# A change to a kernel

A Trainium2 kernel in Tile for eight cores. Each change is traced through the code before it is run; then its result is given, and at the end why.

## The inputs

From the reference program:

~~~python
kernel_name = 'mk_adj_preln_d1_adj_r2_14d646'
~~~

The reference program's inputs, by name, type and shape, before any split over the cores:

~~~text
x: bfloat16 [2048, 256]
adj: bfloat16 [2048, 2048]
L0_gnn_W1: bfloat16 [256, 64]
L0_gnn_W2: bfloat16 [64, 64]
L0_gnn_W3: bfloat16 [256, 64]
L0_gnn_U1: bfloat16 [2, 256, 256]
L0_gnn_U2: bfloat16 [2, 256, 256]
L0_gnn_U3: bfloat16 [2, 256, 256]
L0_gnn_gamma: bfloat16 [256]
L0_gnn_beta: bfloat16 [256]
~~~

## The kernel

This version passes the check below.

~~~python
import concourse.bass as bass
from concourse import mybir
F32 = mybir.dt.float32
BF16 = mybir.dt.bfloat16
I16 = mybir.dt.int16
AF = mybir.ActivationFunctionType
OP = mybir.AluOpType
N, D, DA = 2048, 256, 64
EN = mybir.EngineType
NB = 11
EPS = 1e-5
SHIFT = 41.5
TOP = 0x5D6A
FIRST = TOP - 930
CACT = (896, N)
HW_ = 386
def input_shard_spec():
    return {"x": (("core_a", "core_b", "hbm"), None)}
def kernel(tc, ins, outs):
    nc = tc.nc
    x, adj = ins["x"], ins["adj"]
    W1, W2, W3 = ins["L0_gnn_W1"], ins["L0_gnn_W2"], ins["L0_gnn_W3"]
    U1, U2, U3 = ins["L0_gnn_U1"], ins["L0_gnn_U2"], ins["L0_gnn_U3"]
    gamma, beta = ins["L0_gnn_gamma"], ins["L0_gnn_beta"]
    out = outs[0]
    V, A, T, G, SY = nc.vector, nc.scalar, nc.tensor, nc.gpsimd, nc.sync
    with (
        tc.sbuf_pool(name="sb", bufs=1) as sb,
        tc.sbuf_pool(name="wk", bufs=2) as wk,
        tc.psum_pool(name="psL", bufs=3) as psL,
        tc.psum_pool(name="psf", bufs=2) as psf,
    ):
        x_sb = sb.tile([128, 2, D], BF16, name="x_sb")
        SY.dma_start(out=x_sb[:], in_=x.rearrange("(t p) f -> p t f", p=128))
        A.preload_act_table_set("natural_log_exp_and_others")
        W3s = sb.tile([128, 2, DA], BF16, name="W3s")
        W1s = sb.tile([128, 2, DA], BF16, name="W1s")
        W2s = sb.tile([DA, DA], BF16, name="W2s")
        A.dma_start(out=W3s[:], in_=W3.rearrange("(k p) f -> p k f", p=128))
        A.dma_start(out=W1s[:], in_=W1.rearrange("(k p) f -> p k f", p=128))
        A.dma_start(out=W2s[:], in_=W2[:, :])
        pid = SY.partition_id()
        adjr = sb.tile([128, 2, N], BF16, name="adjr")
        for t in range(2):
            SY.dma_start(out=adjr[:, t, :], in_=adj[bass.ds(pid * 256 + t * 128, 128), :])
        ones = sb.tile([128, 512], BF16, name="ones")
        V.memset(ones[:], 1.0)
        epst = sb.tile([128, 1], F32, name="epst")
        V.memset(epst[:], EPS)
        ident = sb.tile([128, 128], BF16, name="ident")
        G.affine_select(
            out=ident[:], in_=ones[:, 0:128], pattern=[[-1, 128]], compare_op=OP.is_equal,
            fill=0.0, base=0, channel_multiplier=1,
        )
        posI64 = sb.tile([128, 128], BF16, name="posI64")
        V.tensor_scalar(out=posI64[:], in0=ident[:], scalar1=64.0, scalar2=None, op0=OP.mult)
        negI64 = sb.tile([128, 128], BF16, name="negI64")
        V.tensor_scalar(out=negI64[:], in0=ident[:], scalar1=-64.0, scalar2=None, op0=OP.mult)
        delta = sb.tile([128, NB, 2], F32, name="delta")
        for b in range(NB):
            G.memset(delta[:, b, 0:1], -float(1 << (b - 1)) if b else -1.0)
            G.memset(delta[:, b, 1:2], float(1 << (b - 1)) if b else 0.0)
        first_code = sb.tile([128, 1], I16, name="first_code")
        G.memset(first_code[:], FIRST)
        HB = sb.tile([128, 2, HW_], BF16, name="HB")
        HG = sb.tile([128, 8, 2, HW_], BF16, name="HG")
        VB = sb.tile([128, 2, 258], BF16, name="VB")
        VG = sb.tile([128, 8, 2, 258], BF16, name="VG")
        PG = sb.tile([128, 8, 2, 512], BF16, name="PG")
        KG = [[sb.tile([128, 8, 128], BF16, name=f"KG{s}{t}") for t in range(2)] for s in range(2)]
        OG = sb.tile([128, 8, 2, D], BF16, name="OG")
        Pown = sb.tile([128, 2, 512], BF16, name="Pown")
        oown = sb.tile([128, 2, D], BF16, name="oown")
        G.memset(HB[:, :, 384:386], 1.0)
        G.memset(VB[:, :, 256:258], 1.0)
        with tc.collective(
            replica_groups=[list(range(8))],
            shared_outs=[HG[:], VG[:], PG[:], OG[:]] + [KG[s][t][t * 64 : t * 64 + 64] for s in range(2) for t in range(2)],
            sems=9,
        ) as cc:
            sK00, sK01, sH, sP, sK10, sK11, sV, sO0, sO1 = cc.sems
            def send(dst, src, sem, pat):
                inc = cc.remote_dma_broadcast_einops(dst, src, remote_sem=sem, repeat=pat)
                cc.wait_inc(sem, inc, acquire=[dst])
            def rstd_of(mv, name):
                n = mv.shape[1]
                ln = wk.tile([128, n], F32, name=f"ln{name}")
                A.activation(out=ln[:], in_=mv[:, :, 1], func=AF.Ln, bias=epst[:], scale=1.0)
                r = wk.tile([128, n], F32, name=f"rstd{name}")
                A.activation(out=r[:], in_=ln[:], func=AF.Exp, scale=-0.5)
                return r
            order = tc.manual_schedule(engines={EN.PE, EN.DVE, EN.Activation, EN.Pool})
            order.__enter__()
            warm = psL.tile([128, 512], F32, name="L", tag="L")
            for n in range(8):
                T.matmul(out=warm[:], lhsT=ones[:, 0:128], rhs=ones[:], start=True, stop=True)
            st = wk.tile([128, 2, 6], F32, name="stx")
            mv = wk.tile([128, 2, 2], F32, name="mvx")
            xn = sb.tile([128, 2, D], BF16, name="xn")
            hT = sb.tile([128, 2, D], BF16, name="hT")
            Kown = [sb.tile([128, 128], BF16, name=f"Kown{s}") for s in range(2)]
            def send_keys(s, t, sem):
                hs = slice(t * 64, t * 64 + 64)
                send(KG[s][t][hs], Kown[s][hs, :], sem, "R p f -> S p R f")
            rstd, pt = [None] * 2, [None] * 2
            for t in range(2):
                V.bn_stats(out=st[:, t, :], in_=x_sb[:, t, :])
                V.bn_aggr(out=mv[:, t, :], in_=st[:, t, :])
                rstd[t] = rstd_of(mv[:, t : t + 1, :], f"x{t}")
            for t in range(2):
                V.tensor_scalar(out=xn[:, t, :], in0=x_sb[:, t, :], scalar1=mv[:, t, 0:1], scalar2=rstd[t][:],
                                op0=OP.subtract, op1=OP.mult)
                pt[t] = psf.tile([128, 2, 128], BF16, name="f", tag="f")
                for k in range(2):
                    T.transpose(out=pt[t][:, k, :], in_=xn[:, t, k * 128 : k * 128 + 128], identity=ident[:])
            for t in range(2):
                if t == 0:
                    V.tensor_scalar(out=hT[:, :, 0:128], in0=pt[t][:], scalar1=0.0, scalar2=None, op0=OP.max)
                else:
                    A.activation(out=hT[:, :, 128:256], in_=pt[t][:], func=AF.Relu)
            ST = sb.tile([128, 16, 256], BF16, name="ST")
            def transpose_adj(t, g, copy, pool=psf, tag="f"):
                pt = pool.tile([128, 4, 128], BF16, name=tag, tag=tag)
                for a in range(4):
                    T.transpose(out=pt[:, a, :], in_=adjr[:, t, (g * 4 + a) * 128 : (g * 4 + a) * 128 + 128], identity=ident[:])
                copy(out=ST[:, g * 4 : g * 4 + 4, t * 128 : t * 128 + 128], in_=pt[:])
            for t, copy in enumerate((V.tensor_copy, A.copy)):
                kp = psf.tile([128, 128], F32, name="f", tag="f")
                for k in range(2):
                    T.matmul(out=kp[t * 64 : t * 64 + 64, :], lhsT=W3s[:, k, :], rhs=hT[:, k, t * 128 : t * 128 + 128],
                             start=(k == 0), stop=(k == 1))
                copy(out=Kown[0][t * 64 : t * 64 + 64, :], in_=kp[t * 64 : t * 64 + 64, :])
                send_keys(0, t, (sK00, sK01)[t])
            qp = psL.tile([64, 256], F32, name="L", tag="L")
            for k in range(2):
                T.matmul(out=qp[:], lhsT=W1s[:, k, :], rhs=hT[:, k, :], start=(k == 0), stop=(k == 1))
            q1 = sb.tile([64, 256], BF16, name="q1")
            A.copy(out=q1[:], in_=qp[:])
            transpose_adj(0, 0, V.tensor_copy)
            V.tensor_scalar(out=HB[:, :, 0:256], in0=xn[:], scalar1=0.0, scalar2=None, op0=OP.max)
            qp2 = psL.tile([128, 256], F32, name="L", tag="L")
            for c in range(2):
                T.matmul(out=qp2[c * 64 : c * 64 + 64, :], lhsT=W2s[:], rhs=q1[:], start=True, stop=True)
            Q = [sb.tile([128, 256], BF16, name=f"Q{s}") for s in range(2)]
            A.copy(out=Q[0][:], in_=qp2[:])
            transpose_adj(0, 1, A.copy, psL, "L")
            transpose_adj(0, 2, V.tensor_copy)
            pr = psL.tile([128, 2, 2, 64], BF16, name="L", tag="L")
            T.transpose(out=pr[:, 0, :, :].rearrange("p a b -> p (a b)"), in_=Kown[0][:], identity=ident[:])
            for t in range(2):
                T.transpose(out=pr[:, 1, t, :], in_=Q[0][0:64, t * 128 : t * 128 + 128], identity=ident[0:64, 0:64])
            for q in range(2):
                V.tensor_copy(out=HB[:, :, 256 + q * 64 : 320 + q * 64], in_=pr[:, q, :, :])
            send(HG[:], HB[:], sH, "R p t f -> S p R t f")
            transpose_adj(0, 3, V.tensor_copy)
            adjc = sb.tile([128, 16, 256], BF16, name="adjc")
            G.tensor_copy(out=adjc[0:1, 0, 0:1], in_=KG[0][0][0:1, 0, 0:1])
            gate = SY.dma_start(out=adjc[:], in_=adj[:, bass.ds(pid * 256, 256)].rearrange("(j p) f -> p j f", p=128))
            Ucat = sb.tile([128, 2, 1024], BF16, name="Ucat")
            U3s = sb.tile([128, 2, 2, D], BF16, name="U3s")
            gam = sb.tile([128, D], BF16, name="gam")
            bet = sb.tile([128, D], BF16, name="bet")
            with tc.issue_after(gate.ins):
                for s in range(2):
                    for u, U in enumerate((U1, U2)):
                        SY.dma_start(
                            out=Ucat[:, :, s * 512 + u * 256 : s * 512 + u * 256 + 256],
                            in_=U[s].rearrange("(k p) f -> p k f", p=128),
                        )
                    SY.dma_start(out=U3s[:, :, s, :], in_=U3[s].rearrange("(k p) f -> p k f", p=128))
                SY.dma_start(out=gam[:], in_=gamma[None, :].broadcast_to([128, D]))
                SY.dma_start(out=bet[:], in_=beta[None, :].broadcast_to([128, D]))
            class Row:
                def __init__(r, s, it):
                    r.s, r.it, r.nm, r.L, r.bias = s, it, f"{s}{it}", {}, {}
                    r.neg = wk.tile([128, 2], F32, name=f"neg{it}")
                    r.ca = CACT[it]
                def logits(r, c):
                    t = r.L[c] = psL.tile([128, 2, 512], F32, name="L", tag="L")
                    for q in range(2):
                        T.matmul(out=t[:, q, :],
                                 lhsT=Q[r.s][c * 64 : c * 64 + 64, r.it * 128 : r.it * 128 + 128],
                                 rhs=KG[r.s][c][c * 64 : c * 64 + 64, q * 4 : q * 4 + 4, :].rearrange("p a b -> p (a b)"),
                                 start=True, stop=True)
                def rowmax(r, c):
                    neg = r.neg[:, c : c + 1]
                    V.tensor_reduce(out=neg, in_=r.L[c][:].rearrange("p a b -> p (a b)"), axis=mybir.AxisListType.X,
                                    op=OP.max, negate=True)
                    r.bias[c] = wk.tile([128, 1], F32, name=f"bias{c}{r.it}")
                    if c == 0:
                        V.tensor_scalar(out=r.bias[0][:], in0=neg, scalar1=SHIFT, scalar2=None, op0=OP.add)
                    else:
                        V.tensor_scalar(out=r.bias[1][:], in0=neg, scalar1=SHIFT, scalar2=r.bias[0][:], op0=OP.add, op1=OP.min)
                def exp(r, c):
                    if c == 0:
                        r.P = wk.tile([128, N], BF16, name=f"P{r.it}")
                        r.S = wk.tile([128, 3], F32, name=f"S{r.it}")
                        cuts = [0, 1024] if r.ca == N else [0, r.ca, 1024]
                    else:
                        cuts = [1024, N]
                        r.fac = wk.tile([128, 1], F32, name=f"fac{r.it}")
                        A.activation(out=r.fac[:], in_=r.bias[0][:], func=AF.Exp, bias=r.bias[1][:], scale=-1.0)
                    L = r.L[c][:].rearrange("p a b -> p (a b)")
                    for n, (lo, hi) in enumerate(zip(cuts, cuts[1:])):
                        A.activation(out=r.P[:, lo:hi], in_=L[:, lo - c * 1024 : hi - c * 1024], func=AF.Exp, bias=r.bias[c][:],
                                     scale=1.0, accum_out=r.S[:, c * 2 + n : c * 2 + n + 1])
                def rescale(r):
                    V.tensor_scalar(out=r.P[:, 0:1024], in0=r.P[:, 0:1024], scalar1=r.fac[:], scalar2=None, op0=OP.mult)
                    n = 1 if r.ca == N else 2
                    G.tensor_scalar(out=r.S[:, 0:n], in0=r.S[:, 0:n], scalar1=r.fac[:], scalar2=None, op0=OP.mult)
                def start(r):
                    r.code, r.t = first_code[:], first_code[:].bitcast(BF16)
                def constant(r):
                    S = r.S
                    tot = wk.tile([128, 1], F32, name=f"tot{r.it}")
                    r.init = wk.tile([128, 1], F32, name=f"init{r.it}")
                    if r.ca == N:
                        V.tensor_scalar(out=r.init[:], in0=S[:, 0:1], scalar1=S[:, 2:3], scalar2=6.4, op0=OP.add, op1=OP.mult)
                    else:
                        V.tensor_scalar(out=tot[:], in0=S[:, 1:2], scalar1=S[:, 2:3], scalar2=-57.6, op0=OP.add, op1=OP.mult)
                        V.scalar_tensor_tensor(out=r.init[:], in0=S[:, 0:1], scalar=6.4, in1=tot[:], op0=OP.mult, op1=OP.add)
                def bounds(r, b):
                    r.ab = wk.tile([128, 2], F32, name=f"ab{r.it}")
                    G.tensor_tensor(out=r.ab[:], in0=r.code.broadcast_to([128, 2]), in1=delta[:, b, :], op=OP.add)
                def relu(r):
                    r.g = wk.tile([128, 1], F32, name=f"g{r.it}")
                    ju = wk.tile([128, r.ca], BF16, name=f"ju{r.it}")
                    A.activation(out=ju[:], in_=r.P[:, 0 : r.ca], func=AF.Relu, bias=r.t, scale=-1.0, accum_out=r.g[:])
                def u(r):
                    r.f = psf.tile([128, 64], F32, name="f", tag="f")
                    if r.ca < N:
                        u = wk.tile([128, N - r.ca], BF16, name=f"u{r.it}")
                        V.tensor_scalar(out=u[:], in0=r.P[:, r.ca : N], scalar1=r.t, scalar2=None, op0=OP.max)
                        for c in range((N - r.ca) // 64):
                            T.matmul(out=r.f[:], lhsT=posI64[:], rhs=u[:, c * 64 : c * 64 + 64], start=(c == 0), stop=False)
                def v(r, q=0, nq=1):
                    if q == 0:
                        r.vt = wk.tile([128, N], BF16, name=f"v{r.it}")
                    w = N // nq
                    sl = slice(q * w, q * w + w)
                    V.tensor_scalar(out=r.vt[:, sl], in0=r.P[:, sl], scalar1=r.t, scalar2=r.t, op0=OP.is_lt, op1=OP.mult)
                    for c in range(q * w // 64, (q + 1) * w // 64):
                        T.matmul(out=r.f[:], lhsT=negI64[:], rhs=r.vt[:, c * 64 : c * 64 + 64],
                                 start=(r.ca == N and c == 0), stop=(c == 31))
                def red(r):
                    jr = wk.tile([128, 64], BF16, name=f"jr{r.it}")
                    r.d = wk.tile([128, 1], F32, name=f"d{r.it}")
                    V.tensor_scalar(out=jr[:], in0=r.f[:], scalar1=r.g[:], scalar2=r.init[:], op0=OP.add, op1=OP.add, accum_out=r.d[:])
                def clip(r, last=False):
                    nxt = wk.tile([128, 1], I16, name=f"code{r.it}")
                    if r.it == 0 or last:
                        V.scalar_tensor_tensor(out=nxt[:], in0=r.d[:], scalar=r.ab[:, 1:2], in1=r.ab[:, 0:1], op0=OP.min, op1=OP.max)
                    else:
                        G.tensor_scalar(out=nxt[:], in0=r.d[:], scalar1=r.ab[:, 1:2], scalar2=r.ab[:, 0:1], op0=OP.min, op1=OP.max)
                    r.code, r.t = nxt[:], nxt[:].bitcast(BF16)
                def mask(r, q, nq):
                    if q == 0:
                        r.m = wk.tile([128, N], BF16, name="m")
                        r.wT = sb.tile([128, 16, 128], BF16, name=f"wT{r.nm}")
                        r.pt = {}
                    w = N // nq
                    sl = slice(q * w, q * w + w)
                    V.tensor_scalar(out=r.m[:, sl], in0=r.P[:, sl], scalar1=r.t, scalar2=None, op0=OP.is_ge)
                def keep(r, g, ng, e=V):
                    w = N // ng
                    sl = slice(g * w, g * w + w)
                    e.tensor_tensor(out=r.m[:, sl], in0=r.m[:, sl], in1=r.P[:, sl], op=OP.mult)
                def turn(r, g, ng):
                    n = 16 // ng
                    pt = r.pt[g] = psL.tile([128, n, 128], BF16, name="L", tag="L")
                    for a in range(n):
                        T.transpose(out=pt[:, a, :], in_=r.m[:, (g * n + a) * 128 : (g * n + a) * 128 + 128], identity=ident[:])
                def store(r, g, ng, copy):
                    n = 16 // ng
                    copy(out=r.wT[:, g * n : g * n + n, :], in_=r.pt[g][:])
                def apply(r, acc, rhs, g):
                    for jt in range(g * 4, g * 4 + 4):
                        T.matmul(out=acc[:], lhsT=r.wT[:, jt, :], rhs=rhs(jt), start=(jt == 0), stop=(jt == 15))
            fill = []
            late = {V: [], A: [], G: []}
            def flush(e):
                work, late[e] = late[e], []
                for w in work:
                    w()
            def use(budget):
                while fill and budget > 0:
                    cost, work = fill.pop(0)
                    work()
                    budget -= cost
            def drain():
                while fill:
                    use(0.1)
                    flush(A)
                    flush(V)
                    flush(G)
            def search(a, b, per_round, first):
                for k in range(NB):
                    a.bounds(NB - 1 - k)
                    a.relu()
                    if k:
                        flush(A)
                    a.u()
                    if k == 0:
                        b.exp(1)
                    a.v(0, 2)
                    if k == 0:
                        b.rescale()
                    if k >= 1:
                        b.red()
                        b.clip()
                        flush(G)
                    a.v(1, 2)
                    flush(V)
                    if k == 0:
                        a.constant()
                        b.start()
                    b.bounds(NB - 1 - k)
                    b.relu()
                    b.u()
                    b.v()
                    use(first if k < 2 else per_round)
                    if k == 0:
                        b.constant()
                    a.red()
                    a.clip()
                flush(A)
                flush(V)
                flush(G)
                a.mask(0, 1)
                use(0.5)
                a.keep(3, 4, G)
                b.red()
                a.keep(0, 4)
                a.turn(0, 4)
                b.clip(True)
                a.keep(1, 4)
                use(0.2)
                a.turn(1, 4)
                a.keep(2, 4)
                a.turn(2, 4)
                use(0.2)
                a.turn(3, 4)
                for g in range(4):
                    a.store(g, 4, A.copy)
                for q in range(2):
                    b.mask(q, 2)
                    if q == 0:
                        b.keep(1, 4, G)
                        b.keep(0, 4)
                    else:
                        b.keep(2, 4)
                        b.keep(3, 4)
            def close(a, b, apply):
                for g in range(4):
                    apply(a, g)
                    b.turn(g, 4)
                b.store(0, 4, A.copy)
                b.store(1, 4, A.copy)
                b.store(2, 4, A.copy)
            rc = sb.tile([128, 2, 2], F32, name="rc")
            def sums(q, src, t):
                def work():
                    if t == 0:
                        acc["sum"] = psL.tile([128, 2], F32, name="L", tag="L")
                    sc = acc["sum"]
                    for jt in range(16):
                        T.matmul(out=sc[:, t : t + 1], lhsT=src[:, jt, t * 128 : t * 128 + 128],
                                 rhs=ones[:, 0:1], start=(jt == 0), stop=(jt == 15))
                    if t == 1:
                        late[A].append(lambda: A.copy(out=rc[:, q, :], in_=sc[:]))
                        if q == 1:
                            late[A].append(lambda: late[V].append(inverse))
                return work
            def inverse():
                V.tensor_scalar(out=rc[:], in0=rc[:], scalar1=1.0, scalar2=1e-12, op0=OP.add, op1=OP.max)
                V.reciprocal(out=rc[:], in_=rc[:])
            def begin(a, b, hooks):
                a.logits(0)
                hooks[0]()
                a.logits(1)
                hooks[1]()
                b.logits(0)
                hooks[2]()
                a.rowmax(0)
                a.exp(0)
                hooks[3]()
                b.logits(1)
                a.rowmax(1)
                a.exp(1)
                hooks[4]()
                b.rowmax(0)
                b.exp(0)
                hooks[5]()
                a.rescale()
                b.rowmax(1)
                a.start()
            Y = sb.tile([128, 2, D], F32, name="Y")
            base = [HB[:, t, 0:256] for t in range(2)]
            def add_part(t, psum, scale):
                part = wk.tile([128, D], F32, name="part", tag="part", bufs=4)
                if scale is None:
                    A.copy(out=part[:], in_=psum)
                else:
                    A.mul(out=part[:], in_=psum, mul=scale)
                def add():
                    G.tensor_tensor(out=Y[:, t, :], in0=base[t], in1=part[:], op=OP.add)
                    base[t] = Y[:, t, :]
                late[G].append(add)
            GT = sb.tile([128, 2, 256], BF16, name="GT")
            acc = {}
            def gt(k, n, pool, tag):
                def work():
                    if n == 0:
                        acc[k] = pool.tile([128, 256], F32, name=tag, tag=tag)
                    gp = acc[k]
                    if n < 8:
                        for jt in range(n * 2, n * 2 + 2):
                            T.matmul(out=gp[:], lhsT=HG[:, jt // 2, jt % 2, k * 128 : k * 128 + 128], rhs=ST[:, jt, :],
                                     start=(jt == 0), stop=False)
                        return
                    for t in range(2):
                        T.matmul(out=gp[:, t * 128 : t * 128 + 128], lhsT=HB[:, t, k * 128 : k * 128 + 128], rhs=ident[:],
                                 start=False, stop=(t == 1))
                    late[A].append(lambda: A.copy(out=GT[:, k, :], in_=gp[:]))
                return work
            def prod(t, half, pool=psL, tag="L"):
                def work():
                    pp = pool.tile([128, 512], F32, name=tag, tag=tag)
                    for k in range(2):
                        T.matmul(out=pp[:], lhsT=GT[:, k, t * 128 : t * 128 + 128],
                                 rhs=Ucat[:, k, half * 512 : half * 512 + 512], start=(k == 0), stop=(k == 1))
                    if pool is psf:
                        evac(pp)
                    else:
                        late[A].append(lambda: evac(pp))
                def evac(pp):
                    for q in range(2):
                        if half:
                            A.mul(out=Pown[:, t, q * 256 : q * 256 + 256], in_=pp[:, q * 256 : q * 256 + 256], mul=rc[:, q, t : t + 1])
                        else:
                            add_part(t, pp[:, q * 256 : q * 256 + 256], rc[:, q, t : t + 1])
                return work
            rows = [Row(0, 0), Row(0, 1)]
            a, b = rows
            def adj_late(g):
                return lambda: transpose_adj(1, g, A.copy)
            idle = lambda: None
            begin(a, b, (adj_late(0), adj_late(1), idle, adj_late(2), adj_late(3), idle))
            for n in range(5):
                gt(0, n, psL, "L")()
            for k in range(2):
                for n in range(0 if k else 5, 9):
                    fill.append((0.27, gt(k, n, psL, "L")))
            for q, src in enumerate((ST, adjc)):
                for t in range(2):
                    fill.append((0.27 + 10 * q * t, sums(q, src, t)))
            for t in range(2):
                fill.append((0.53, prod(t, 1)))
            KK = sb.tile([128, 2, 2, 64], BF16, name="KK")
            rden = sb.tile([128, 2], F32, name="rden")
            KQ = {}
            def kq(r, *gs):
                if 0 in gs:
                    KQ[r.it] = psf.tile([128, 129], F32, name="f", tag="f")
                for g in gs:
                    r.apply(KQ[r.it], lambda jt: HG[:, jt % 8, jt // 8, 256:385], g)
            def kq_recip(r):
                V.reciprocal(out=rden[:, r.it : r.it + 1], in_=KQ[r.it][:, 128:129])
            def kq_scale(r, *engines):
                it, acc_ = r.it, KQ[r.it]
                for q, e in enumerate(engines):
                    src, dst, by = acc_[:, q * 64 : q * 64 + 64], KK[:, it, q, :], rden[:, it : it + 1]
                    if e is A:
                        A.mul(out=dst, in_=src, mul=by)
                    else:
                        V.tensor_scalar(out=dst, in0=src, scalar1=by, scalar2=None, op0=OP.mult)
            def kq_turn(r):
                it = r.it
                hs = slice(it * 64, it * 64 + 64)
                pk = psf.tile([128, 2, 128], BF16, name="f", tag="f")
                T.transpose(out=pk[hs, 0, :], in_=KK[:, it, 0, :], identity=ident[:])
                V.tensor_copy(out=Kown[1][hs, :], in_=pk[hs, 0, :])
                send_keys(1, it, (sK10, sK11)[it])
                for c in range(2):
                    T.transpose(out=pk[c * 64 : c * 64 + 64, 1, :], in_=KK[:, it, 1, :], identity=ident[:])
                A.copy(out=Q[1][:, it * 128 : it * 128 + 128], in_=pk[:, 1, :])
            XT = sb.tile([128, 2, 2, 128], BF16, name="XT")
            XA = {}
            def xa_part(r, g, pool, tag):
                it = r.it
                if g == 0:
                    XA[it] = pool.tile([128, 2, 128], F32, name=tag, tag=tag)
                k = g // 2
                for jt in range(g % 2 * 8, g % 2 * 8 + 8):
                    T.matmul(out=XA[it][:, k, :], lhsT=HG[:, jt % 8, jt // 8, k * 128 : k * 128 + 128],
                             rhs=r.wT[:, jt, :], start=(jt == 0), stop=(jt == 15))
            def xa_store(r):
                A.copy(out=XT[:, r.it, :, :], in_=XA[r.it][:])
            def prod_v(r, pool, tag):
                it = r.it
                vp = pool.tile([128, 512], F32, name=tag, tag=tag)
                for k in range(2):
                    T.matmul(out=vp[:], lhsT=XT[:, it, k, :], rhs=U3s[:, k, :, :].rearrange("p a b -> p (a b)"),
                             start=(k == 0), stop=(k == 1))
                def evac():
                    A.mul(out=VB[:, it, 0:256], in_=vp[:, 256:512], mul=rden[:, it : it + 1])
                    if it == 1:
                        send(VG[:], VB[:], sV, "R p t f -> S p R t f")
                    add_part(it, vp[:, 0:256], rden[:, it : it + 1])
                if pool is psf:
                    evac()
                else:
                    late[A].append(evac)
            search(a, b, 0.53, 0.8)
            drain()
            close(a, b, kq)
            kq_recip(a)
            kq_scale(a, A, A)
            b.store(3, 4, V.tensor_copy)
            kq(b, 0, 1)
            kq_turn(a)
            kq(b, 2, 3)
            kq_recip(b)
            kq_scale(b, V, A)
            kq_turn(b)
            send(PG[:], Pown[:], sP, "R p t f -> S p R t f")
            xa_part(a, 0, psf, "f")
            prev, rows = rows, [Row(1, 0), Row(1, 1)]
            a, b = rows
            def xa_parts(r, *gs):
                def work():
                    for g in gs:
                        xa_part(r, g, psf, "f")
                return work
            def xa_rest():
                xa_store(prev[0])
                xa_parts(prev[1], 0, 1, 2, 3)()
            def second(t, jt):
                def work():
                    if jt == 0:
                        acc[t] = psL.tile([128, 512], F32, name="L", tag="L")
                    zp = acc[t]
                    T.matmul(out=zp[:], lhsT=ST[:, jt, t * 128 : t * 128 + 128], rhs=PG[:, jt // 2, jt % 2, :],
                             start=(jt == 0), stop=(jt == 15))
                    if jt == 15:
                        late[A].append(lambda: evac(zp))
                def evac(zp):
                    for q in range(2):
                        add_part(t, zp[:, q * 256 : q * 256 + 256], rc[:, q, t : t + 1])
                return work
            def own(t, q):
                def add():
                    part = wk.tile([128, D], F32, name="part", tag="part", bufs=4)
                    G.tensor_scalar(out=part[:], in0=Pown[:, t, q * 256 : q * 256 + 256], scalar1=rc[:, q, t : t + 1],
                                    scalar2=None, op0=OP.mult)
                    G.tensor_tensor(out=Y[:, t, :], in0=base[t], in1=part[:], op=OP.add)
                    base[t] = Y[:, t, :]
                return lambda: late[G].append(add)
            for jt in range(16):
                fill.append((0.27, second(0, jt)))
            for t in range(2):
                fill.append((0.53, prod(t, 0)))
            for t in range(2):
                for q in range(2):
                    fill.append((0.0, own(t, q)))
                    for jt in range(4):
                        fill.append((0.27, second(1, (t * 2 + q) * 4 + jt)))
            for r in prev:
                fill.insert(16 + r.it, (0.53, lambda r=r: prod_v(r, psL, "L")))
            begin(a, b, (xa_parts(prev[0], 1), idle, xa_parts(prev[0], 2), idle, lambda: (xa_parts(prev[0], 3)(), xa_rest()),
                         lambda: xa_store(prev[1])))
            use(2.0)
            xb = sb.tile([128, 2, D], F32, name="xb")
            for t in range(2):
                G.tensor_tensor(out=xb[:, t, :], in0=x_sb[:, t, :], in1=bet[:], op=OP.add)
            def finish(r):
                it = r.it
                av = AV[it]
                rd = wk.tile([128, 1], F32, name="rd")
                V.reciprocal(out=rd[:], in_=av[:, 256:257])
                Y2 = r.Y2 = wk.tile([128, D], F32, name="Y2")
                V.scalar_tensor_tensor(out=Y2[:], in0=av[:, 0:256], scalar=rd[:], in1=Y[:, it, :], op0=OP.mult, op1=OP.add)
                sty = wk.tile([128, 1, 6], F32, name="sty")
                r.mv = wk.tile([128, 1, 2], F32, name="mvy")
                V.bn_stats(out=sty[:, 0, :], in_=Y2[:])
                V.bn_aggr(out=r.mv[:, 0, :], in_=sty[:, 0, :])
                r.rs = rstd_of(r.mv, "y")
            def emit(r):
                it = r.it
                yn = wk.tile([128, D], F32, name="yn")
                V.scalar_tensor_tensor(out=yn[:], in0=r.Y2[:], scalar=r.mv[:, 0, 0:1], in1=gam[:], op0=OP.subtract, op1=OP.mult)
                V.scalar_tensor_tensor(out=oown[:, it, :], in0=yn[:], scalar=r.rs[:], in1=xb[:, it, :], op0=OP.mult, op1=OP.add)
                send(OG[:, :, it, :], oown[:, it, :], (sO0, sO1)[it], "R p f -> S p R f")
            AV = {}
            def av(r, *gs):
                if 0 in gs:
                    AV[r.it] = psf.tile([128, 257], F32, name="f", tag="f")
                for g in gs:
                    r.apply(AV[r.it], lambda jt: VG[:, jt % 8, jt // 8, 0:257], g)
            search(a, b, 0.53, 0.8)
            drain()
            close(a, b, av)
            b.store(3, 4, A.copy)
            av(b, 0, 1, 2, 3)
            finish(a)
            emit(a)
            finish(b)
            emit(b)
            order.__exit__(None, None, None)
        for t in range(2):
            for q, e in enumerate((SY, A)):
                e.dma_start(out=out[q * 1024 : q * 1024 + 1024, :].rearrange("(r t p) f -> p r t f", r=4, t=2)[:, :, t, :],
                            in_=OG[:, q * 4 : q * 4 + 4, t, :])
~~~

## The check

Each version is built for the chip and then run in the instruction-level simulator with its race detector on. The run must end, and the outputs must be finite and agree with the reference within bounds. A version can fail by a data race, a semaphore race, a deadlock, NaN or inf, wrong values, a read of memory that it has not written, or a refusal by the build. The simulator fills memory that was never written with NaN and refuses most reads of bytes that still belong to an earlier tile. Tile gives a tile its slot at its first write; tiles of one tag take their slots in the order in which the code first writes them, while other ready work may be reordered; a deadlock over slots is found when the kernel is built. The race detector takes semaphore waits and drains, with what follows from them, as order. Queue order serves between TensorE's matmuls and transposes, except in the row-tile case below; on another engine it does not order a compute instruction's write after an earlier compute instruction's read, whatever the distance. It also counts as data races, when nothing orders them, two engines on one PSUM bank and 32-partition quadrant, reads included; two matmuls from different row tiles of one tiling mode into one bank and quadrant; and two Pool instructions in which different Q7 cores both read or both write the same 16 partitions, the cores being counted from each operand's start partition. A wait on an engine's compute instruction covers its earlier compute instructions. Most reads of SBUF or PSUM bytes last written under another tensor's name are refused, padding included.

## Change 1, to the kernel above

~~~diff
--- before.py
+++ after.py
@@ -12,8 +12,8 @@
 SHIFT = 41.5
 TOP = 0x5D6A
 FIRST = TOP - 930
-CACT = (896, N)
-HW_ = 386
+CACT = (1024, N)
+HW_ = 130
 def input_shard_spec():
     return {"x": (("core_a", "core_b", "hbm"), None)}
 def kernel(tc, ins, outs):
@@ -62,8 +62,10 @@
             G.memset(delta[:, b, 1:2], float(1 << (b - 1)) if b else 0.0)
         first_code = sb.tile([128, 1], I16, name="first_code")
         G.memset(first_code[:], FIRST)
-        HB = sb.tile([128, 2, HW_], BF16, name="HB")
-        HG = sb.tile([128, 8, 2, HW_], BF16, name="HG")
+        HB = sb.tile([128, 2, D], BF16, name="HB")
+        HG = sb.tile([128, 8, 2, D], BF16, name="HG")
+        RB = sb.tile([128, 2, HW_], BF16, name="RB")
+        RG = sb.tile([128, 8, 2, HW_], BF16, name="RG")
         VB = sb.tile([128, 2, 258], BF16, name="VB")
         VG = sb.tile([128, 8, 2, 258], BF16, name="VG")
         PG = sb.tile([128, 8, 2, 512], BF16, name="PG")
@@ -71,14 +73,14 @@
         OG = sb.tile([128, 8, 2, D], BF16, name="OG")
         Pown = sb.tile([128, 2, 512], BF16, name="Pown")
         oown = sb.tile([128, 2, D], BF16, name="oown")
-        G.memset(HB[:, :, 384:386], 1.0)
+        G.memset(RB[:, :, 128:130], 1.0)
         G.memset(VB[:, :, 256:258], 1.0)
         with tc.collective(
             replica_groups=[list(range(8))],
-            shared_outs=[HG[:], VG[:], PG[:], OG[:]] + [KG[s][t][t * 64 : t * 64 + 64] for s in range(2) for t in range(2)],
-            sems=9,
+            shared_outs=[HG[:], RG[:], VG[:], PG[:], OG[:]] + [KG[s][t][t * 64 : t * 64 + 64] for s in range(2) for t in range(2)],
+            sems=10,
         ) as cc:
-            sK00, sK01, sH, sP, sK10, sK11, sV, sO0, sO1 = cc.sems
+            sK00, sK01, sH, sR, sP, sK10, sK11, sV, sO0, sO1 = cc.sems
             def send(dst, src, sem, pat):
                 inc = cc.remote_dma_broadcast_einops(dst, src, remote_sem=sem, repeat=pat)
                 cc.wait_inc(sem, inc, acquire=[dst])
@@ -124,6 +126,7 @@
                 for a in range(4):
                     T.transpose(out=pt[:, a, :], in_=adjr[:, t, (g * 4 + a) * 128 : (g * 4 + a) * 128 + 128], identity=ident[:])
                 copy(out=ST[:, g * 4 : g * 4 + 4, t * 128 : t * 128 + 128], in_=pt[:])
+            G.tensor_scalar(out=HB[:], in0=xn[:], scalar1=0.0, scalar2=None, op0=OP.max)
             for t, copy in enumerate((V.tensor_copy, A.copy)):
                 kp = psf.tile([128, 128], F32, name="f", tag="f")
                 for k in range(2):
@@ -131,13 +134,13 @@
                              start=(k == 0), stop=(k == 1))
                 copy(out=Kown[0][t * 64 : t * 64 + 64, :], in_=kp[t * 64 : t * 64 + 64, :])
                 send_keys(0, t, (sK00, sK01)[t])
+            send(HG[:], HB[:], sH, "R p t f -> S p R t f")
             qp = psL.tile([64, 256], F32, name="L", tag="L")
             for k in range(2):
                 T.matmul(out=qp[:], lhsT=W1s[:, k, :], rhs=hT[:, k, :], start=(k == 0), stop=(k == 1))
             q1 = sb.tile([64, 256], BF16, name="q1")
             A.copy(out=q1[:], in_=qp[:])
             transpose_adj(0, 0, V.tensor_copy)
-            V.tensor_scalar(out=HB[:, :, 0:256], in0=xn[:], scalar1=0.0, scalar2=None, op0=OP.max)
             qp2 = psL.tile([128, 256], F32, name="L", tag="L")
             for c in range(2):
                 T.matmul(out=qp2[c * 64 : c * 64 + 64, :], lhsT=W2s[:], rhs=q1[:], start=True, stop=True)
@@ -150,8 +153,8 @@
             for t in range(2):
                 T.transpose(out=pr[:, 1, t, :], in_=Q[0][0:64, t * 128 : t * 128 + 128], identity=ident[0:64, 0:64])
             for q in range(2):
-                V.tensor_copy(out=HB[:, :, 256 + q * 64 : 320 + q * 64], in_=pr[:, q, :, :])
-            send(HG[:], HB[:], sH, "R p t f -> S p R t f")
+                V.tensor_copy(out=RB[:, :, q * 64 : 64 + q * 64], in_=pr[:, q, :, :])
+            send(RG[:], RB[:], sR, "R p t f -> S p R t f")
             transpose_adj(0, 3, V.tensor_copy)
             adjc = sb.tile([128, 16, 256], BF16, name="adjc")
             G.tensor_copy(out=adjc[0:1, 0, 0:1], in_=KG[0][0][0:1, 0, 0:1])
@@ -194,30 +197,26 @@
                 def exp(r, c):
                     if c == 0:
                         r.P = wk.tile([128, N], BF16, name=f"P{r.it}")
-                        r.S = wk.tile([128, 3], F32, name=f"S{r.it}")
-                        cuts = [0, 1024] if r.ca == N else [0, r.ca, 1024]
+                        r.S = wk.tile([128, 2], F32, name=f"S{r.it}")
                     else:
-                        cuts = [1024, N]
                         r.fac = wk.tile([128, 1], F32, name=f"fac{r.it}")
                         A.activation(out=r.fac[:], in_=r.bias[0][:], func=AF.Exp, bias=r.bias[1][:], scale=-1.0)
                     L = r.L[c][:].rearrange("p a b -> p (a b)")
-                    for n, (lo, hi) in enumerate(zip(cuts, cuts[1:])):
-                        A.activation(out=r.P[:, lo:hi], in_=L[:, lo - c * 1024 : hi - c * 1024], func=AF.Exp, bias=r.bias[c][:],
-                                     scale=1.0, accum_out=r.S[:, c * 2 + n : c * 2 + n + 1])
+                    A.activation(out=r.P[:, c * 1024 : c * 1024 + 1024], in_=L, func=AF.Exp, bias=r.bias[c][:], scale=1.0,
+                                 accum_out=r.S[:, c : c + 1])
                 def rescale(r):
                     V.tensor_scalar(out=r.P[:, 0:1024], in0=r.P[:, 0:1024], scalar1=r.fac[:], scalar2=None, op0=OP.mult)
-                    n = 1 if r.ca == N else 2
-                    G.tensor_scalar(out=r.S[:, 0:n], in0=r.S[:, 0:n], scalar1=r.fac[:], scalar2=None, op0=OP.mult)
+                    G.tensor_scalar(out=r.S[:, 0:1], in0=r.S[:, 0:1], scalar1=r.fac[:], scalar2=None, op0=OP.mult)
                 def start(r):
                     r.code, r.t = first_code[:], first_code[:].bitcast(BF16)
                 def constant(r):
                     S = r.S
-                    tot = wk.tile([128, 1], F32, name=f"tot{r.it}")
                     r.init = wk.tile([128, 1], F32, name=f"init{r.it}")
                     if r.ca == N:
-                        V.tensor_scalar(out=r.init[:], in0=S[:, 0:1], scalar1=S[:, 2:3], scalar2=6.4, op0=OP.add, op1=OP.mult)
+                        V.tensor_scalar(out=r.init[:], in0=S[:, 0:1], scalar1=S[:, 1:2], scalar2=6.4, op0=OP.add, op1=OP.mult)
                     else:
-                        V.tensor_scalar(out=tot[:], in0=S[:, 1:2], scalar1=S[:, 2:3], scalar2=-57.6, op0=OP.add, op1=OP.mult)
+                        tot = wk.tile([128, 1], F32, name=f"tot{r.it}")
+                        V.tensor_scalar(out=tot[:], in0=S[:, 1:2], scalar1=-57.6, scalar2=None, op0=OP.mult)
                         V.scalar_tensor_tensor(out=r.init[:], in0=S[:, 0:1], scalar=6.4, in1=tot[:], op0=OP.mult, op1=OP.add)
                 def bounds(r, b):
                     r.ab = wk.tile([128, 2], F32, name=f"ab{r.it}")
@@ -293,7 +292,7 @@
                     flush(A)
                     flush(V)
                     flush(G)
-            def search(a, b, per_round, first):
+            def search(a, b, budget):
                 for k in range(NB):
                     a.bounds(NB - 1 - k)
                     a.relu()
@@ -302,6 +301,7 @@
                     a.u()
                     if k == 0:
                         b.exp(1)
+                        flush(A)
                     a.v(0, 2)
                     if k == 0:
                         b.rescale()
@@ -318,7 +318,7 @@
                     b.relu()
                     b.u()
                     b.v()
-                    use(first if k < 2 else per_round)
+                    use(budget[k])
                     if k == 0:
                         b.constant()
                     a.red()
@@ -395,7 +395,7 @@
                 b.rowmax(1)
                 a.start()
             Y = sb.tile([128, 2, D], F32, name="Y")
-            base = [HB[:, t, 0:256] for t in range(2)]
+            base = [HB[:, t, :] for t in range(2)]
             def add_part(t, psum, scale):
                 part = wk.tile([128, D], F32, name="part", tag="part", bufs=4)
                 if scale is None:
@@ -445,17 +445,43 @@
             def adj_late(g):
                 return lambda: transpose_adj(1, g, A.copy)
             idle = lambda: None
-            begin(a, b, (adj_late(0), adj_late(1), idle, adj_late(2), adj_late(3), idle))
-            for n in range(5):
-                gt(0, n, psL, "L")()
-            for k in range(2):
-                for n in range(0 if k else 5, 9):
-                    fill.append((0.27, gt(k, n, psL, "L")))
+            begin(a, b, (lambda: (adj_late(0)(), adj_late(1)()), idle, idle, adj_late(2), adj_late(3), idle))
+            for n in range(9):
+                gt(0, n, psf, "f")()
+            for n in range(9):
+                fill.append((0.27, gt(1, n, psL, "L")))
             for q, src in enumerate((ST, adjc)):
                 for t in range(2):
                     fill.append((0.27 + 10 * q * t, sums(q, src, t)))
             for t in range(2):
                 fill.append((0.53, prod(t, 1)))
+            fill.append((0.0, lambda: late[A].append(lambda: late[G].append(
+                lambda: send(PG[:], Pown[:], sP, "R p t f -> S p R t f")))))
+            for t in range(2):
+                fill.append((0.53, prod(t, 0)))
+            def second(t, jt):
+                def work():
+                    if jt == 0:
+                        acc[t] = psL.tile([128, 512], F32, name="L", tag="L")
+                    zp = acc[t]
+                    T.matmul(out=zp[:], lhsT=ST[:, jt, t * 128 : t * 128 + 128], rhs=PG[:, jt // 2, jt % 2, :],
+                             start=(jt == 0), stop=(jt == 15))
+                    if jt == 15:
+                        late[A].append(lambda: evac(zp))
+                def evac(zp):
+                    for q in range(2):
+                        add_part(t, zp[:, q * 256 : q * 256 + 256], rc[:, q, t : t + 1])
+                return work
+            def own(t, q):
+                def add():
+                    part = wk.tile([128, D], F32, name="part", tag="part", bufs=4)
+                    G.tensor_scalar(out=part[:], in0=Pown[:, t, q * 256 : q * 256 + 256], scalar1=rc[:, q, t : t + 1],
+                                    scalar2=None, op0=OP.mult)
+                    G.tensor_tensor(out=Y[:, t, :], in0=base[t], in1=part[:], op=OP.add)
+                    base[t] = Y[:, t, :]
+                return lambda: late[G].append(add)
+            for jt in range(16):
+                fill.append((0.27, second(0, jt)))
             KK = sb.tile([128, 2, 2, 64], BF16, name="KK")
             rden = sb.tile([128, 2], F32, name="rden")
             KQ = {}
@@ -463,7 +489,7 @@
                 if 0 in gs:
                     KQ[r.it] = psf.tile([128, 129], F32, name="f", tag="f")
                 for g in gs:
-                    r.apply(KQ[r.it], lambda jt: HG[:, jt % 8, jt // 8, 256:385], g)
+                    r.apply(KQ[r.it], lambda jt: RG[:, jt % 8, jt // 8, 0:129], g)
             def kq_recip(r):
                 V.reciprocal(out=rden[:, r.it : r.it + 1], in_=KQ[r.it][:, 128:129])
             def kq_scale(r, *engines):
@@ -477,13 +503,14 @@
             def kq_turn(r):
                 it = r.it
                 hs = slice(it * 64, it * 64 + 64)
-                pk = psf.tile([128, 2, 128], BF16, name="f", tag="f")
-                T.transpose(out=pk[hs, 0, :], in_=KK[:, it, 0, :], identity=ident[:])
-                V.tensor_copy(out=Kown[1][hs, :], in_=pk[hs, 0, :])
+                pk = psL.tile([128, 128], BF16, name="L", tag="L")
+                T.transpose(out=pk[hs, :], in_=KK[:, it, 0, :], identity=ident[:])
+                V.tensor_copy(out=Kown[1][hs, :], in_=pk[hs, :])
                 send_keys(1, it, (sK10, sK11)[it])
+                pq = psL.tile([128, 128], BF16, name="L", tag="L")
                 for c in range(2):
-                    T.transpose(out=pk[c * 64 : c * 64 + 64, 1, :], in_=KK[:, it, 1, :], identity=ident[:])
-                A.copy(out=Q[1][:, it * 128 : it * 128 + 128], in_=pk[:, 1, :])
+                    T.transpose(out=pq[c * 64 : c * 64 + 64, :], in_=KK[:, it, 1, :], identity=ident[:])
+                A.copy(out=Q[1][:, it * 128 : it * 128 + 128], in_=pq[:])
             XT = sb.tile([128, 2, 2, 128], BF16, name="XT")
             XA = {}
             def xa_part(r, g, pool, tag):
@@ -511,7 +538,7 @@
                     evac()
                 else:
                     late[A].append(evac)
-            search(a, b, 0.53, 0.8)
+            search(a, b, (0.8, 0.8, 0.8, 0.8, 0.8, 0.53, 0.53, 1.07, 1.07, 1.07, 1.07))
             drain()
             close(a, b, kq)
             kq_recip(a)
@@ -520,11 +547,11 @@
             kq(b, 0, 1)
             kq_turn(a)
             kq(b, 2, 3)
+            xa_part(a, 0, psf, "f")
             kq_recip(b)
             kq_scale(b, V, A)
             kq_turn(b)
-            send(PG[:], Pown[:], sP, "R p t f -> S p R t f")
-            xa_part(a, 0, psf, "f")
+            xa_part(a, 1, psf, "f")
             prev, rows = rows, [Row(1, 0), Row(1, 1)]
             a, b = rows
             def xa_parts(r, *gs):
@@ -532,44 +559,15 @@
                     for g in gs:
                         xa_part(r, g, psf, "f")
                 return work
-            def xa_rest():
-                xa_store(prev[0])
-                xa_parts(prev[1], 0, 1, 2, 3)()
-            def second(t, jt):
-                def work():
-                    if jt == 0:
-                        acc[t] = psL.tile([128, 512], F32, name="L", tag="L")
-                    zp = acc[t]
-                    T.matmul(out=zp[:], lhsT=ST[:, jt, t * 128 : t * 128 + 128], rhs=PG[:, jt // 2, jt % 2, :],
-                             start=(jt == 0), stop=(jt == 15))
-                    if jt == 15:
-                        late[A].append(lambda: evac(zp))
-                def evac(zp):
-                    for q in range(2):
-                        add_part(t, zp[:, q * 256 : q * 256 + 256], rc[:, q, t : t + 1])
-                return work
-            def own(t, q):
-                def add():
-                    part = wk.tile([128, D], F32, name="part", tag="part", bufs=4)
-                    G.tensor_scalar(out=part[:], in0=Pown[:, t, q * 256 : q * 256 + 256], scalar1=rc[:, q, t : t + 1],
-                                    scalar2=None, op0=OP.mult)
-                    G.tensor_tensor(out=Y[:, t, :], in0=base[t], in1=part[:], op=OP.add)
-                    base[t] = Y[:, t, :]
-                return lambda: late[G].append(add)
-            for jt in range(16):
-                fill.append((0.27, second(0, jt)))
-            for t in range(2):
-                fill.append((0.53, prod(t, 0)))
+            for r in prev:
+                fill.append((0.53, lambda r=r: prod_v(r, psL, "L")))
             for t in range(2):
                 for q in range(2):
                     fill.append((0.0, own(t, q)))
                     for jt in range(4):
                         fill.append((0.27, second(1, (t * 2 + q) * 4 + jt)))
-            for r in prev:
-                fill.insert(16 + r.it, (0.53, lambda r=r: prod_v(r, psL, "L")))
-            begin(a, b, (xa_parts(prev[0], 1), idle, xa_parts(prev[0], 2), idle, lambda: (xa_parts(prev[0], 3)(), xa_rest()),
+            begin(a, b, (xa_parts(prev[0], 2), idle, xa_parts(prev[0], 3), lambda: xa_store(prev[0]), xa_parts(prev[1], 0, 1, 2, 3),
                          lambda: xa_store(prev[1])))
-            use(2.0)
             xb = sb.tile([128, 2, D], F32, name="xb")
             for t in range(2):
                 G.tensor_tensor(out=xb[:, t, :], in0=x_sb[:, t, :], in1=bet[:], op=OP.add)
@@ -597,7 +595,7 @@
                     AV[r.it] = psf.tile([128, 257], F32, name="f", tag="f")
                 for g in gs:
                     r.apply(AV[r.it], lambda jt: VG[:, jt % 8, jt // 8, 0:257], g)
-            search(a, b, 0.53, 0.8)
+            search(a, b, (0.53,) * 11)
             drain()
             close(a, b, av)
             b.store(3, 4, A.copy)
~~~

### Trace

1. Hunks in order.
- `CACT`, `HW_`: row 0's split moves from 896 to 1024; `HW_` becomes 130.
- `HB`/`HG` shrink to D columns; new `RB`/`RG` hold 130 columns; the ones memset moves to `RB`.
- `shared_outs` gains `RG`, `sems=10`, and `sR` is added.
- The ReLU into `HB` moves from VectorE to Pool and earlier; its send is hoisted; `RB` gets its own send.
- `exp`, `rescale`, `constant`: `S` has 2 columns.
- `search` takes a budget tuple and gains a `flush(A)` at k=0.
- `begin`: both early adjacency groups go in hook 0; all of `gt(0, n)` goes to `psf`.
- The first fill list gains the `PG` send, `prod(t, 0)` and `second(0, jt)`.
- `kq` reads `RG`; `kq_turn` uses two `psL` tiles; `xa_part` calls move; the old `PG` send and `use(2.0)` go; the second fill list is shortened.

2. The split. With `r.ca` = 1024, `relu` covers P[0:1024] and `u` covers 1024 columns, 16 chunks of 64 (c = 0, 8, 15 in range). `start=(c == 0)` opens the group and `v` ends it at c=31. `constant` forms 6.4·S0 − 57.6·S1; the old form was 6.4·S0 − 57.6·(S1+S2) with the cut at 896. The two exp halves write S[:, 0:1] and S[:, 1:2], and `rescale` touches only column 0. Row 1 adds S0 and S1. The algebra agrees.

3. `HB`, `RB`. Old row: 2·386·2 = 1544 bytes. New: 2·256·2 + 2·130·2 = 1544 bytes, so SBUF is unchanged, and the eightfold gathers likewise. Pool reads `xn` (SBUF, written by VectorE) and writes SBUF; no PSUM operand. `RB` columns 0:128 come from the `pr` copies and 128:130 from the memset, all 130 before `send(RG...)`. `kq` reads 0:129 with 128 as the ones column. `gt` reads k·128 up to 256 of `HG`, inside D. Closed.

4. Does `gt(0, n)` in `psf` block the two `f` slots? The accumulator takes one slot and `a.u()` at k=0 the other. `b.u()` needs a third. The new `flush(A)` after `b.exp(1)` issues `A.copy(out=GT[:, 0, :]...)` before `b.u()`, freeing the first slot. No cycle. `ST` is complete beforehand: `adj_late(3)` in hook 4 precedes `gt`.

5. First fill list by hand: 9 × `gt(1, n)` at 0.27; sums at 0.27, 0.27, 0.27, 10.27; two `prod(t, 1)` at 0.53; the send item at 0.0; two `prod(t, 0)` at 0.53; 16 × `second(0, jt)` at 0.27. `use` goes on while `budget > 0`.
- k=0: 0.8 → 0.53 → 0.26 → −0.01: gt 0–2. k=1: gt 3–5. k=2: gt 6–8, and the `GT[:, 1]` copy joins `late[A]`.
- k=3: that copy is flushed; three sums.
- k=4: `rc[:, 0]` is flushed; the 10.27 sum ends the budget.
- k=5: `flush(A)` emits `rc[:, 1]` and queues `inverse`; `flush(V)` emits it; then `prod(0, 1)`, 0.53 − 0.53 = 0.
- k=6: the Pown t=0 evacuation; `prod(1, 1)`.
- k=7: the Pown t=1 evacuation; budget 1.07.

6. Trip k=7 continued. The send item costs 0.0 and only does `late[A].append(lambda: late[G].append(...send(PG...)))`. `prod(0, 0)` leaves 0.54 and `prod(1, 0)` leaves about 0.01. That is still above zero, so `use` pops one more item: `second(0, 0)`. Its `work()` directly issues `T.matmul(out=zp[:], lhsT=ST[:, 0, 0:128], rhs=PG[:, 0, 0, :], start=True...)`.

7. When is the `PG` send traced? After `use` in k=7 only `a.red()` and `a.clip()` follow. At k=8 `flush(A)` moves the send into `late[G]`, and `flush(G)` after `b.clip()` calls it. Only there do the remote broadcast and `cc.wait_inc(sem, inc, acquire=[dst])` on `PG` appear. So `second(0, 0)` precedes both in program order.

8. Can anything else put bytes in `PG` or order that matmul? `PG` is written nowhere but by this broadcast; no memset touches it. The dependence is taken from earlier accesses, and the `wait_inc` that acquires `PG` is not among them, so the matmul waits on no `sP` count. `manual_schedule` on PE, as its name and engine list say, holds the written order, so the read is not moved past k=8. All eight cores run this code, so each one's send also comes at its k=8, after `Pown` is complete. `PG[:, 0, 0, :]`, core 0's part, is thus normally unwritten when read. If the read itself were let through, NaN in SBUF would enter `zp`, and from it `Y`.

9. Is the arithmetic of 1.07 robust? 1.07 − 0.0 − 0.53 − 0.53 is about 0.01, far above rounding. Had the budget been 1.06 the pop would turn on rounding; here it does not. `second(0, 1)` onward runs at k=8 after that trip's `flush(G)`, behind the acquire; only jt=0 is early.

10. A peer's later write into `PG` slot 0 is also not visibly ordered after this early read, a possible data race. It would be met only when the write comes, after the read itself.

11. Remaining places. `acc[1]` is shared by `gt` and `second`, but `gt(1, 8)` ends at k=2, and its late copy holds its own `gp`. In `kq_turn`, `pk` and `pq` each sit in their own `psL` slot and are evacuated in the same call. `XA[0]` takes the slot of `KQ[0]`, whose reciprocal and scaling are already issued. `XA[1]` follows `KQ[1]` likewise, and `xa_store(prev[0])` in hook 3 follows part 3 in hook 2. These close.

12. Weighing. The early `PG` read at k=7 is certain on every schedule and comes first; the race with peers' writes is possible and later. NaN downstream would be a consequence of the same read. The forecast is a failure by a read of memory that nothing has written yet, with NaN as the next likeliest label.

Verdict before the run: it reads memory that it has not written, or goes out of bounds (chance of passing: 4 in 100).

### Result

The version read memory that it had not written, or went out of bounds.

~~~text
concourse.bass_interp.WorkerFailure: Worker process crashed during simulation: 1 (exit code 1), 2 (exit code 1), 3 (exit code 1), 4 (exit code 1), 5 (exit code 1), 6 (exit code 1), 7 (exit code 1), 8 (exit code 1)
Worker 1 raised RuntimeError: Attempt to read data for sbuf tensor PG_161 (id: 24) accessed memory that's uninitialized
(The other workers' errors are in this exception's `raised`, and on stderr.)
~~~

## Trying a fix

Steps 6 to 8 found this: Worker 1's uninitialized `PG_161` is `PG`, read by `second(0, 0)` at k=7 before its send is traced. Entry 7 of the budget must end on `prod(1, 0)`; 1.0 does so, keeping the planned send position.

~~~diff
--- before.py
+++ after.py
@@ -539,5 +539,5 @@
                 else:
                     late[A].append(evac)
-            search(a, b, (0.8, 0.8, 0.8, 0.8, 0.8, 0.53, 0.53, 1.07, 1.07, 1.07, 1.07))
+            search(a, b, (0.8, 0.8, 0.8, 0.8, 0.8, 0.53, 0.53, 1.0, 1.07, 1.07, 1.07))
             drain()
             close(a, b, kq)
~~~

At k=7, 1.0 falls to 0.47 and then −0.06, so no `second` is popped. At k=8 `flush(G)` traces the send before `use`. Twelve pieces follow by k=10 and four between the turns. `drain` then finds `fill` empty, so the `zp` evacuation waits until the second search. Two `psL` slots still rotate through the turns and logits without a cycle. A slot deadlock or a hidden numerical fault remains the smaller risk. Chance of passing: 82 in 100.

The patched version was refused by the build.

~~~text
(TensorTensor: I-374)Source Kernel "test_kernel:timed_kernel"File "kernel.py",line 223 [INTERNAL_ERROR] [NCC_IBIR766] Instruction I-374 (TensorTensor) cannot run on engine Pool: the Pool engine does not support a mixed int/float TensorTensor (in0=int16, in1=float32). This is an instruction-specific engine requirement. Please check if the opcode is allowed to run on this engine with this exact instruction configuration. - Please open a support ticket at https:/issues/new. You may also be able to obtain more information using the 'XLA_IR_DEBUG' and 'XLA_HLO_DEBUG' environment variables.
~~~

### A second try, on top of the first

The run reports no further uninitialized read of `PG`; the first fault is likely gone, and a build refusal that it hid now shows. The message names I-374, a `TensorTensor` on Pool at line 223 with `in0=int16, in1=float32`. The only such call is in `bounds`: `r.code` comes from `first_code` or `nxt`, both `I16`, and `delta` is `F32`. Neither change 1 nor the first patch touches that line. A repair can take the mixed pair off Pool while keeping the fp32 sum. VectorE converts integer operands to fp32, as the Trainium skill's page "VectorE: DVE Perf Modes" states, and the codes lie below 2^24. The other Pool `tensor_tensor` calls, in `keep`, `add_part`, `own` and `xb`, mix no integer with a float, so one line suffices.

~~~diff
--- before.py
+++ after.py
@@ -221,5 +221,5 @@
                 def bounds(r, b):
                     r.ab = wk.tile([128, 2], F32, name=f"ab{r.it}")
-                    G.tensor_tensor(out=r.ab[:], in0=r.code.broadcast_to([128, 2]), in1=delta[:, b, :], op=OP.add)
+                    V.tensor_tensor(out=r.ab[:], in0=r.code.broadcast_to([128, 2]), in1=delta[:, b, :], op=OP.add)
                 def relu(r):
                     r.g = wk.tile([128, 1], F32, name=f"g{r.it}")
~~~

The mixed sum leaves Pool, which removes the refused form, and its values stay exact. In VectorE's written order each `bounds` follows the `clip` that gives its code and precedes the next `clip`. Row 1 may wait for Pool's `clip`, which waits on nothing later on VectorE. The two slots of each `ab` tag still rotate. The remaining risk is another form that the build refuses, such as the int16 output of Pool's `tensor_scalar`, or a hidden numerical fault. Chance of passing: 77 in 100.

The patched version passed the check.

The pass confirms both patches together on the check; no chip ran this. They cure both faults and give up `second(0, 0)`'s place in k=7 and Pool's share in `bounds`. "Must end on `prod(1, 0)`" is too strong: tracing the send earlier would serve. Of the "four between the turns", two precede `a.turn(0)`. "In VectorE's written order" does not hold for row 1, whose `clip`, but for the last, runs on Pool. That the first fault hid the refusal is not shown: the check builds a version before it simulates it. The refused build also says nothing about the read of `PG`; only the last run does.

## Why change 1 failed

An announcement made by `cc.wait_inc(sem, inc, acquire=[dst])` executes nothing by itself and orders this core's later reads and writes of the buffer, not those traced before it, so it has to be traced before the first reader. Before the change the `PG` send was called directly, ahead of the fill list that held `second`.

The second fault is one of engine support: here the build refused a Pool `TensorTensor` that mixes an int16 input with a float32 one. VectorE took the same operands. The kernel before change 1 has the same line and is given as passing, so change 1 did not bring this fault in; nothing printed shows why the build refused the line only here.

A chip would be harmed by the first fault (not run): by the code, the matmul would take whatever `PG[:, 0, 0, :]` held as an operand, and its product is summed into the output.

The trace in hindsight. The forecast was right, and steps 5 to 7 decided it. Step 9 is false in "Had the budget been 1.06 the pop would turn on rounding": 1.06 is exactly twice 0.53 as a double too, so exactly 0 is left and nothing is popped. Step 8 leaned on a guess, "as its name and engine list say", for the PE order; the message bears out the early read. The race of step 10 is not shown by any run; in the patched version every read of `PG` follows the acquire. The trace did not look at the operand types in `bounds`, a line that the change leaves alone and the build later refused.

To carry over. When a send is queued through several deferred lists while its readers are issued directly from a budgeted fill list, count trip by trip whether the announcing `wait_inc` is traced before the first read of its buffer.
